# A change to a kernel

A Trainium2 kernel in raw Bass. Each change is traced through the code before it is run; then its result is given, and at the end why.

## The inputs

From the reference program:

~~~python
kernel_name = 'mk_early_fusion_embed_d1_tok_img512_r4_51fb14'
~~~

The reference program's inputs, by name, type and shape:

~~~text
x: float32 [64, 3, 196, 196]
x_txt: int32 [64, 32]
L0_tok_W: float32 [128, 588]
L0_tok_b: float32 [128]
L0_tok_token: float32 [1, 128]
L0_tok_pos: float32 [197, 128]
L0_txt_emb2: float32 [25000, 128]
L0_txt_emb3: float32 [25000, 128]
L0_txt_emb4: float32 [25000, 128]
L0_attn_w: float32 [511]
L0_attn_uv_w: float32 [128, 640]
L0_attn_o_w: float32 [256, 128]
L0_attn_gamma: float32 [2, 128]
L0_attn_beta: float32 [2, 128]
L0_attn_g: float32 []
L0_attn_res_scale: float32 [128]
L0_ffn_gate_w: float32 [8, 128]
L0_ffn_gate_b: float32 [8]
L0_ffn_sw1: float32 [2, 512, 128]
L0_ffn_sb1: float32 [2, 512]
L0_ffn_sw2: float32 [2, 128, 512]
L0_ffn_sb2: float32 [2, 128]
L0_ffn_rw1: float32 [8, 512, 128]
L0_ffn_rb1: float32 [8, 512]
L0_ffn_rw2: float32 [8, 128, 512]
L0_ffn_rb2: float32 [8, 128]
~~~

## The kernel

This version passes the check below. Parts that the changes do not touch are left out, as marked.

~~~python
from collections import namedtuple
from contextlib import ExitStack
import numpy as np
import concourse.bass as bass
from concourse import mybir
FP32 = mybir.dt.float32
FP16 = mybir.dt.float16
I32 = mybir.dt.int32
U32 = mybir.dt.uint32
ALU = mybir.AluOpType
ACT = mybir.ActivationFunctionType
AXX = mybir.AxisListType.X
P = 128
IMGS, CHANNELS, SIDE, GRID = 64, 3, 196, 14
# ... lines 15 to 20 left out
PAIRS = IMGS // 2
# ... lines 22 to 26 left out
NCH = 2 * IMGS
# ... lines 28 to 32 left out
EXPERTS, SHARED, F = 8, 2, 512
# ... lines 34 to 44 left out
TOKENS = IMGS * SEQ
TILE = 256
TILE_CH = TILE // P
TILES = (2 * TOKENS + EXPERTS * (TILE - 1)) // TILE
WORDS = -(-TILES // 4)
# ... lines 50 to 52 left out
EARLY_PAIRS = 18
LATE_PAIRS = PAIRS - EARLY_PAIRS
# ... lines 55 to 65 left out
Done = namedtuple("Done", "t_out r_out centred exps tagged again_out scattered ws_done top_kept slots_up mid_ready sil routed lg_read w_late b2_up")
# ... lines 67 to 76 left out
def pair_loop(eng, step, lo, hi):
    for i in range(lo, hi):
        step(i, i % 2)
def build(nc, xmain, xrest, tokw_main, tokw_rest, txt, tokb, token, pos, emb2, emb3, emb4,
          w_rel, uv_w, o_w, gamma, beta, g, res, gate_w, gate_b, ffn_w, ffn_b1, shared_b2, routed_b2, out):
    x2t_dram = nc.dram_tensor("x2t_dram", [PAIRS, P, PAIR_COLS], FP32).ap()
# ... lines 83 to 85 left out
    with ExitStack() as keep:
        def sbuf(name, shape, dt=FP32):
            return keep.enter_context(nc.sbuf_tensor(name, shape, dt))
        bank = [keep.enter_context(nc.psum_tensor(f"bank{b}", [P, 512], FP32)) for b in range(8)]
        acc = sbuf("acc", [P, NCH, HID])
# ... lines 91 to 93 left out
        ident = sbuf("ident", [P, P])
        top8 = sbuf("top8", [P, NCH, 8])
        slot_2nd = sbuf("slot_2nd", [P, NCH], U32)
        tag_2nd = sbuf("tag_2nd", [P, NCH, 2])
# ... lines 98 to 105 left out
        attend, done = embed_and_attend(
            nc, keep, bank, acc, w_shared, w_routed, b1, ident, top8, slot_2nd, tag_2nd, region_at, next_at, ones, b2, shared_col, x_cols, row_bufs, slot_1st,
            xmain, xrest, tokw_main, tokw_rest, txt, tokb, token, pos, emb2, emb3, emb4, w_rel, uv_w, o_w, gamma, beta, g, res,
            gate_w, gate_b, ffn_w, ffn_b1, shared_b2, routed_b2, x2t_dram, x2r_dram, slots_dram)
        experts = experts_and_combine(
            nc, keep, done, bank, acc, w_shared, w_routed, b1, ident, top8, slot_2nd, tag_2nd, region_at, next_at, ones, b2, shared_col, x_cols,
# ... lines 112 to 133 left out
def embed_and_attend(nc, keep, bank, acc, w_shared, w_routed, b1, ident, top8, slot_2nd, tag_2nd, region_at, next_at, ones, b2, shared_col,
# ... lines 135 to 137 left out
    with ExitStack() as ctx:
        def sb(name, shape, dt=FP32):
            return ctx.enter_context(nc.sbuf_tensor(name, shape, dt))
# ... lines 141 to 189 left out
        token_1st = sb("token_1st", [P, NCH])
# ... lines 191 to 208 left out
        b2_space = acc[:, NCH - 32:NCH, :].rearrange("p c d -> p (c d)")
# ... lines 210 to 220 left out
        centred, exps = sem("centred"), sem("exps")
# ... lines 222 to 249 left out
        ws_hi, ws_done, top_kept = sem("ws_hi"), sem("ws_done"), sem("top_kept")
# ... lines 251 to 275 left out
        def again_chunks(i):
            return [(k, c) for k, at in enumerate(AGAIN_STEPS) for c in range(4) if at[c] == i]
# ... lines 278 to 284 left out
        def sync(sp, between):
# ... lines 286 to 350 left out
            between(sp)
# ... lines 352 to 355 left out
        def gpsimd(pool, between):
            pool.memset(rel[:, :, :], 0.0).then_inc(zeroed, 1)
            pool.memset(ident[:, :], 0.0).then_inc(const_p, 1)
            pool.wait_ge(const_p, 1)
            pool.affine_select(out=ident[:, :], in_=ident[:, :], compare_op=ALU.not_equal, fill=1.0,
                               base=0, pattern=[[-1, P]], channel_multiplier=1).then_inc(tables, 1)
            for c, (at, _) in enumerate(CHUNKS):
                pool.iota(token_1st[:, c:NCH:2], pattern=[[2 * SEQ, IMGS]], base=2 * at, channel_multiplier=2,
                          allow_small_or_imprecise_dtypes=True).then_inc(const_p, 1)
                pool.iota(tag_2nd[:, c:NCH:2, 0], pattern=[[2 * SEQ, IMGS]], base=2 * at + 1, channel_multiplier=2,
# ... lines 366 to 381 left out
            def gather_text(grp):
# ... lines 383 to 389 left out
                for n, table in enumerate((emb2, emb3)):
                    pool.indirect_dma_start(
                        out=emb[:, n, :], out_offset=None, in_=table,
                        in_offset=bass.IndirectOffsetOnAxis(ap=hash_now[:, n:n + 1], axis=0)).then_inc(emb_in, 16)
            def gather_last(grp):
                pool.indirect_dma_start(
                    out=emb[:, 2, :], out_offset=None, in_=emb4,
                    in_offset=bass.IndirectOffsetOnAxis(ap=hash_now[:, 2:3], axis=0)).then_inc(emb_in, 16)
# ... lines 398 to 404 left out
            def split_w(i):
                pool.wait_ge(ws_hi, i + 1)
                pool.tensor_tensor(block_on_chip(i, 1), stage[:, 0:WBLOCK], block_on_chip(i, 0),
                                   ALU.subtract).then_inc(ws_done, 1)
            def scatter_rows(b, g, buf, chunks=range(4)):
# ... lines 410 to 412 left out
                for c in chunks:
                    m = CHUNKS[c % 2][1]
                    at = buf % 2 * 4 + c
                    pool.indirect_dma_start(
                        out=slots_dram, in_=rows_1st[0:m, buf, c, :], in_offset=None,
                        out_offset=bass.IndirectOffsetOnAxis(ap=slot_1st[0:m, buf // 2, at:at + 1], axis=0)
                    ).then_inc(scattered[buf], 16)
            def scatter_again(k, c):
                if c == 0:
                    pool.wait_ge(tagged, k + 1)
                m = CHUNKS[c % 2][1]
                pool.indirect_dma_start(
                    out=slots_dram, in_=rows_again[again_buf(k)][0:m, c, :], in_offset=None,
                    out_offset=bass.IndirectOffsetOnAxis(ap=slot_2nd[0:m, 4 * k + c:4 * k + c + 1], axis=0)
                ).then_inc(again_out[again_buf(k)], 16)
            def sum_biases(n):
# ... lines 429 to 437 left out
                elif n == 3:
                    pool.tensor_tensor(b2_low[:, :], b2_in[:, 1, :], b2_low[:, :], ALU.subtract).then_inc(b2_up, 1)
                elif n == 4:
                    pool.tensor_tensor(b2[:, :], b2[:, :], b2_low[:, :], ALU.add).then_inc(b2_up, 1)
            def keep_top(b):
                pool.wait_ge(top_ready, 8 * (b + 1))
                settle(pool)
                pool.tensor_copy(top8[:, bass.ds(4 * b, 4), :], mx8[:, b % 2]).then_inc(top_kept, 1)
            def front_powers(n, parity):
                pool.wait_ge(var_ready, 2 * n + 2)
                if reaches(n, 2):
                    pool.wait_ge(xa_ready, n - 1)
                pool.tensor_tensor(rstd[:, parity], var[:, :, :], powers[:, :, :], ALU.pow).then_inc(rstd_ready, 1)
            def mid_powers(i):
                pool.wait_ge(var2_ready, i + 1)
                if reaches(i, 1):
                    pool.wait_ge(x2_ready, i)
                pool.tensor_tensor(rstd2[:, :], var2[:, :], powers[:, 0, :], ALU.pow).then_inc(rstd2_ready, 1)
            def step(i, p, j, q):
                last_ahead = p == 0 and (not isinstance(j, int) or 0 <= j + 2 < IMGS // 4)
                text_ahead = p == 1 and (not isinstance(j, int) or 0 <= j + 3 < IMGS // 4)
                if PAIRS - 3 <= i < PAIRS:
                    end_step(i, j, q)
                    return
                if exists(i - 3):
                    keep_top(i - 3)
                if i == PAIRS + 2:
                    between(pool)
                if exists(i - 4):
                    scatter_rows(i - 4, j - 2, q)
                if text_ahead:
                    gather_text(j + 3)
                if last_ahead:
# ... lines 471 to 482 stand in the diff
                    sum_biases(i - 2)
            def end_step(i, j, q):
                keep_top(i - 3)
                scatter_rows(i - 4, j - 2, q, range(0, 2))
                if i == PAIRS - 1:
                    mid_powers(i)
                scatter_rows(i - 4, j - 2, q, range(2, 4))
                if i < PAIRS - 1:
                    mid_powers(i)
                for k, c in again_chunks(i):
                    scatter_again(k, c)
            gather_text(0)
            gather_last(0)
            sum_text(0)
            pool.wait_ge(w_in, 16 * N_W)
            steps(pool, step)
        def vector(dve, between):
            own = Own(dve, setup_v)
            for b in range(FIRST_BANKS):
                own.did(dve.memset(bank[b][:, :], 0.0))
            dve.wait_ge(txt_in, 16)
            own.did(dve.tensor_copy(tsh[:, :, :], tshi[:, :, :]))
            own.wait()
            own.did(dve.scalar_tensor_tensor(out=hsh[:, 0, :], in0=tsh[:, 1, :], scalar=float(BASE),
                                             in1=tsh[:, 0, :], op0=ALU.mult, op1=ALU.add))
            for n in (1, 2):
                own.wait()
                own.did(dve.scalar_tensor_tensor(out=hsh[:, n, :], in0=tsh[:, n + 1, :],
# ... lines 511 to 528 left out
            dve.tensor_tensor(hashes[:, :, :], hsh[:, :, :], hq[:, :, :], ALU.subtract).then_inc(hashed, 1)
# ... lines 530 to 536 left out
            own.did(dve.tensor_copy(hT[:, :, :, 0:1].rearrange("p s i o -> p (s i) o"),
                                    tokbt[:, 1:2].rearrange("p (o t) -> p o t", t=1).to_broadcast([P, 4, 1])))
            def xnT_low(n, parity):
                dve.wait_ge(xnT_hi, n + 1)
                dve.tensor_tensor(xnT[:, parity, 1, :], tr2_bank[:, 0:PAIR_SEQ], xnT[:, parity, 0, :],
                                  ALU.subtract).then_inc(xnT_ready, 1)
            def halves_low(b, buf):
                dve.wait_ge(rows_hi, b + 1)
                dve.tensor_tensor(rows_16[:, buf, :, HID:2 * HID], x2_rows[:, :, :], rows_16[:, buf, :, 0:HID],
                                  ALU.subtract).then_inc(rows_ready, 1)
            def assemble(n, parity):
# ... lines 548 to 550 left out
                dve.tensor_tensor(hT[:, parity, :, 1:1 + PATCHES],
                                  tokb_bank[:, 0:PAIR_PATCHES].rearrange("p (i n) -> p i n", i=2),
                                  posb[:, 1:1 + PATCHES].rearrange("p (o n) -> p o n", o=1)
                                  .to_broadcast([P, 2, PATCHES]), ALU.add).then_inc(hT_ready, 1)
            def norm_stats(k, src, stats, mv, sem, done):
# ... lines 556 to 562 left out
                last.then_inc(done, 1)
# ... lines 564 to 566 left out
            def front_norm(n, parity):
# ... lines 568 to 572 left out
                for c in range(4):
                    last = dve.tensor_scalar(xn[:, c, :], hn[:, parity, c, :], mv[:, c, 0:1], scl[:, c:c + 1],
                                             ALU.subtract, ALU.mult)
# ... lines 576 to 588 left out
            def residual(n, parity):
                dve.wait_ge(xa_ready, n + 1)
                part = acc[:, bass.ds(4 * n, 4), :]
                dve.tensor_tensor(part, xa[:, parity], resb[:, :].rearrange("p (o d) -> p o d", o=1)
                                  .to_broadcast([P, 4, HID]), ALU.mult).then_inc(scaled_ready, 1)
# ... lines 594 to 631 left out
            def top(b, parity):
                dve.wait_ge(lg_done, b + 1)
                if reaches(b, 2):
                    dve.wait_ge(top_kept, b - 1)
                dve.tensor_tensor(lgs[:, :, :], tr2_bank[:, LOGITS_AT:LOGITS_AT + 4 * EXPERTS].rearrange("p (c e) -> p c e", c=4),
                                  gateb[:, :].rearrange("p (o e) -> p o e", o=1).to_broadcast([P, 4, EXPERTS]),
# ... lines 638 to 646 left out
            def choose(g):
# ... lines 648 to 651 left out
                dve.tensor_tensor(hot[:, :, :, :],
                                  expert_no[:, :].rearrange("p (o q e) -> p o q e", o=1, q=1)
                                  .to_broadcast([P, GROUP, 2, EXPERTS]),
                                  mi8[:, :, :, 0:2].rearrange("p a c (k o) -> p (a c) k o", o=1)
                                  .to_broadcast([P, GROUP, 2, EXPERTS]), ALU.is_equal).then_inc(chosen, 1)
                dve.wait_ge(chosen, g + 1)
                dve.tensor_tensor(both[:, :, :], hot[:, :, 0, :], hot[:, :, 1, :], ALU.add).then_inc(both_up, 1)
            def slots(g, half, used):
# ... lines 660 to 664 left out
                dve.tensor_tensor(place[:, :, :], cols[:, 0:GROUP, :],
                                  next_at[:, :].rearrange("p (o e) -> p o e", o=1).to_broadcast([P, GROUP, EXPERTS]),
# ... lines 667 to 669 left out
                dve.tensor_tensor(picked[:, :, :, :],
                                  place[:, :, :].rearrange("p c (o e) -> p c o e", o=1).to_broadcast([P, GROUP, 2, EXPERTS]),
                                  hot[:, :, :, :], ALU.mult).then_inc(routed, 1)
                dve.wait_ge(routed, 3 * g + 3)
                with nc.allow_low_precision(reason="each sum has one whole number below 2**24 and zeros"):
                    dve.reduce_sum(slot_2nd[:, bass.ds(GROUP * g, GROUP)], picked[:, :, 1, :], axis=AXX)
                    dve.reduce_sum(slot_1st[:, half, :], picked[:, :, 0, :], axis=AXX).then_inc(slots_up, 1)
            def step(i, p, j, q):
# ... lines 678 to 709 left out
                if i == AGAIN_AT - 2:
                    dve.wait_ge(top_kept, AGAIN)
                    dve.tensor_tensor(tag_2nd[:, 0:4 * AGAIN, 1], top8[:, 0:4 * AGAIN, 1], top8[:, 0:4 * AGAIN, 0],
                                      ALU.subtract).then_inc(centred, 1)
# ... lines 714 to 742 left out
                    slots(j - 1, (j - 1) % 2, 64 * ((j - 1) // 2))
                else:
                    top(i - 2, p)
            def uvw_low():
                dve.wait_ge(uvw_hi, 1)
                dve.wait_ge(tables, 2)
                dve.scalar_tensor_tensor(out=uvw16[:, 1, :], in0=uvw[:, :], scalar=gs[:, 0:1], in1=uvw16[:, 0, :],
                                         op0=ALU.mult, op1=ALU.subtract).then_inc(uvw_ready, 1)
                dve.tensor_copy(gate16[:, 0, :], gatew[:, :]).then_inc(uvw_ready, 1)
                dve.wait_ge(uvw_ready, 2)
                dve.tensor_tensor(gate16[:, 1, :], gatew[:, :], gate16[:, 0, :], ALU.subtract).then_inc(uvw_ready, 1)
            own.wait()
            steps(dve, step, PAIRS - 1)
            b = PAIRS - 1
            halves_low(b - 1, (b - 1) % ROW_BUFS)
            middle(b)
            mid_variance(b)
            between(dve, 0)
            mid_shift(b)
            top(b - 2, 1)
            choose(GROUPS - 2)
            between(dve, 1)
            slots(GROUPS - 2, 0, 16 * (b - 3))
            between(dve, 2)
            halves_low(b, b % ROW_BUFS)
            between(dve, 3)
            between(dve, 4)
            top(b - 1, 0)
            between(dve, 5)
# ... lines 772 to 777 stand in the diff
            act.activation(silu_first[:, :], ident[:, 0:1], ACT.Silu)
            act.wait_ge(w_in, 16 * N_W)
            act.wait_ge(setup_v, BANKS_UP)
            act.wait_ge(tables, 2)
            act.activation(uvw16[:, 0, :], uvw[:, :], ACT.Copy, scale=gs[:, 0:1]).then_inc(uvw_hi, 1)
            def copy_text(grp):
                act.wait_ge(txt_done, grp + 1)
                if not (isinstance(grp, int) and grp == 0):
                    act.wait_ge(tr1_done, 2 * grp)
                act.activation(hT[:, :, :, 1 + PATCHES:SEQ],
                               tr1_bank[:, 0:P].rearrange("p (s i n) -> p s i n", s=2, i=2),
                               ACT.Copy).then_inc(txt_copied, 1)
            def copy_h(n, parity):
                act.wait_ge(tr1_done, n + 1)
                if reaches(n, 2):
                    act.wait_ge(residual_ready, n - 1)
                act.activation(hn[:, parity], tr1_bank[:, :].rearrange("p (c d) -> p c d", c=4),
                               ACT.Copy).then_inc(hn_ready, 1)
            def copy_xnT(n, parity):
                act.wait_ge(tr2_done, n + 1)
                if reaches(n, 2):
                    act.wait_ge(uv_done, 5 * n - 5)
                act.activation(xnT[:, parity, 0, :], tr2_bank[:, 0:PAIR_SEQ], ACT.Copy).then_inc(xnT_hi, 1)
            def uv(i, parity, r):
                src = uv_bank[(parity + r) % 2]
                later = reaches(i, 1)
                act.wait_ge(uv_done, 5 * i + r + 1)
                if r == 0:
                    if later:
# ... lines 807 to 851 left out
            def step(i, p, j, q):
# ... lines 853 to 889 left out
                if i == AGAIN_AT - 1:
                    act.wait_ge(centred, 1)
                    act.activation(tag_2nd[:, 0:4 * AGAIN, 1], tag_2nd[:, 0:4 * AGAIN, 1], ACT.Exp).then_inc(exps, 1)
            def tag_again(k):
                if k == 0:
                    act.wait_ge(exps, 1)
# ... lines 896 to 899 left out
            between(act, 0)
            second_norm(b - 1, (b - 1) % ROW_BUFS)
            halves_hi(b - 1, (b - 1) % ROW_BUFS)
            between(act, 1)
            between(act, 2)
            second_norm(b, b % ROW_BUFS)
            between(act, 3)
            halves_hi(b, b % ROW_BUFS)
            between(act, 4)
        def tensor(pe, between):
            def text(grp):
# ... lines 911 to 913 left out
                pe.transpose(tr1_bank[:, 0:P], esum[:, :], ident[:, :]).then_inc(txt_done, 1)
# ... lines 915 to 925 left out
            def to_rows(n, parity, grp):
# ... lines 927 to 930 left out
                for img in range(2):
                    for c, (at, rows) in enumerate(CHUNKS):
                        q = 2 * img + c
                        last = pe.transpose(tr1_bank[0:rows, q * HID:(q + 1) * HID],
                                            hT[:, parity, img, at:at + rows], ident[:, :])
                last.then_inc(tr1_done, 1)
            def to_columns(src, done):
                for img in range(2):
                    for c, (at, rows) in enumerate(CHUNKS):
                        last = pe.transpose(tr2_bank[:, img * SEQ + at:img * SEQ + at + rows],
                                            src[0:rows, 2 * img + c, :], ident[0:rows, 0:rows])
                last.then_inc(done, 1)
# ... lines 943 to 966 left out
            def rank(g):
# ... lines 968 to 972 left out
                for c in range(GROUP):
                    rows = CHUNKS[c % 2][1]
                    n = GROUP + 1 - c
                    pe.matmul(cols[:, c:, :], ones[0:rows, :], both[0:rows, c:c + 1, :].to_broadcast([rows, n, EXPERTS]),
# ... lines 977 to 1088 left out
            for _ in range(WARM):
                pe.transpose(tr1_bank[:, 0:P], ident[:, :], ident[:, :])
# ... lines 1091 to 1094 left out
            between(pe, 0)
            av(b, 0)
            av(b, 1)
            between(pe, 1)
# ... lines 1099 to 1101 left out
            between(pe, 2)
            rank(GROUPS - 2)
            between(pe, 3)
            logits(b - 1, 0)
            between(pe, 4)
            between(pe, 5)
            between(pe, 6)
            between(pe, 7)
            logits(b, 1)
            between(pe, 8)
            rank(GROUPS - 1)
            between(pe, 9)
    done = Done(t_out, r_out, centred, exps, tagged, again_out, scattered, ws_done, top_kept, slots_up, mid_ready, sil, routed, lg_read, w_late, b2_up)
    return {"sync": sync, "gpsimd": gpsimd, "vector": vector, "scalar": scalar, "tensor": tensor}, done
class SharedExperts:
    NG = SHARED * NF
    NJ = NG // 2
    def __init__(self, nc, keep, tag, first, count, flip, up_bank, down_bank, acc, w_shared, b1, out_bias, ident, x_cols, gel, hid, y_cols,
                 x2t_dram, before=None, after=None):
# ... lines 1121 to 1123 left out
        (self.w_hi, self.w_lo), self.b1, self.out_bias, self.ident = w_shared, b1, out_bias, ident
        self.x_cols, self.gel, self.hid, self.y_cols = x_cols, gel, hid, y_cols
        self.up_bank, self.down_bank, self.before = up_bank, down_bank, before
        self.after = after
        self.xt_in = after.xt_in if after else [sem(f"xt_in{n}") for n in range(2)]
        self.up_done, self.down_done = sem("up_done"), sem("down_done")
        self.gel_ready, self.hid_ready, self.acc_done = sem("gel_ready"), sem("hid_ready"), sem("acc_done")
        self.past = after.count if after else 0
        self.hid_hi = after.hid_hi if after else sem("hid_hi")
        self.y_copied = after.y_copied if after else sem("y_copied")
        self.turned = after.turned if after else sem("turned")
# ... lines 1135 to 1149 left out
    def up(self, pe, k, parity, f):
        if f == 0:
            came = len(range(parity, self.after.count, 2)) if self.after else 0
# ... lines 1153 to 1161 left out
    def gelu(self, act, k, f):
        act.wait_ge(self.up_done, self.NG * k + f + 1)
        if f % 2 == 0 and not (isinstance(k, int) and k == 0 and f < 4):
            act.wait_ge(self.hid_ready, self.NJ * k + f // 2 - 1)
        act.activation(self.gel[:, f // 2 % 2, f % 2, :], self.up_dst(k, f), ACT.Gelu,
                       bias=self.b1[:, f:f + 1]).then_inc(self.gel_ready, 1)
    def split(self, dve, k, parity, j):
        half = (parity + self.flip) % 2
        dve.wait_ge(self.gel_ready, self.NG * k + 2 * j + 2)
        if not (isinstance(k, int) and k < 2) and j == 0:
            dve.wait_ge(self.down_done, k - 1)
        hi, lo = self.hid[:, half, 0, 2 * j:2 * j + 2, :], self.hid[:, half, 1, 2 * j:2 * j + 2, :]
        dve.tensor_copy(hi, self.gel[:, j % 2]).then_inc(self.hid_hi, 1)
        dve.wait_ge(self.hid_hi, self.NJ * (self.past + k) + j + 1)
        dve.tensor_tensor(lo, self.gel[:, j % 2], hi, ALU.subtract).then_inc(self.hid_ready, 1)
# ... lines 1177 to 1180 left out
    def down(self, pe, k, j, img=None):
# ... lines 1182 to 1186 left out
        pe.wait_ge(self.hid_ready, self.NJ * k + j + 1)
# ... lines 1188 to 1195 left out
        if j == self.NJ - 1:
# ... lines 1197 to 1200 left out
            act.wait_ge(self.turned, self.past + k)
        at = self.span(img)
        act.activation(self.y_cols[:, at], self.result(k, img)[:, at], ACT.Identity, bias=self.out_bias).then_inc(self.y_copied, 1)
    def turn(self, pe, k, img=None):
        pe.wait_ge(self.y_copied, self.past + k + 1 + (img or 0))
        dst = self.result(k, img)
        for i in range(2) if img is None else (img,):
            for c, (at, n) in enumerate(CHUNKS):
                q = 2 * i + c
                last = pe.transpose(dst[0:n, q * HID:(q + 1) * HID], self.y_cols[:, i * SEQ + at:i * SEQ + at + n], self.ident[:, :])
        last.then_inc(self.turned, 1)
    def accumulate(self, dve, k, img=None):
        dve.wait_ge(self.turned, self.past + k + 1 + (img or 0))
        at, n = (0, 4) if img is None else (2 * img, 2)
        first = 4 * (self.first + k) + at
        part = self.acc[:, first:first + n, :]
        dve.tensor_tensor(part, part, self.result(k, img)[:, at * HID:(at + n) * HID].rearrange("p (c d) -> p c d", c=n),
                          ALU.add).then_inc(self.acc_done, 1)
def experts_and_combine(nc, keep, done, bank, acc, w_shared, w_routed, b1, ident, top8, slot_2nd, tag_2nd, region_at, next_at, ones, b2, shared_col,
                        x_cols, row_bufs, x2t_dram, x2r_dram, slots_dram, y_dram, out):
    LAG = 2
    ROWS_BUFS, TILE_BUFS, Y_BUFS, Y_TILES = 4, 8, 5, 8
    assert TILES <= NCH
    with ExitStack() as ctx:
        def sb(name, shape, dt=FP32):
            return ctx.enter_context(nc.sbuf_tensor(name, shape, dt))
        def sem(name):
            return keep.enter_context(nc.semaphore(name))
# ... lines 1229 to 1234 stand in the diff
        zeros = sb("zeros", [P, EXPERTS])
        weight_1st = sb("weight_1st", [P, NCH])
        tiles_i = sb("tiles_i", [P, EXPERTS], I32)
        tiles_f = sb("tiles_f", [P, EXPERTS])
        ends = sb("ends", [P, EXPERTS])
        jump = sb("jump", [P, EXPERTS])
        fill_at = sb("fill_at", [P, EXPERTS], I32)
        tile_e = sb("tile_e", [P, 2 + 4 * WORDS])
        word_f = sb("word_f", [P, WORDS])
        experts_word = sb("experts_word", [P, WORDS], I32)
        base_f = sb("base_f", [P, TILES])
        tile_base = sb("tile_base", [P, TILES], I32)
        expd = scratch[:, 0:1024].rearrange("p (c e) -> p c e", e=8)
        place = scratch[:, 1024:2048].rearrange("p (c e) -> p c e", e=EXPERTS)
        picked = scratch[:, 2048:3072].rearrange("p (c e) -> p c e", e=EXPERTS)
        y = scratch[:, :].rearrange("p (b i c w) -> p b i c w", b=Y_BUFS, i=2, c=2)
        rows_s = row_bufs
        gel_s = gel_all[:, 0:4 * PAIR_SEQ].rearrange("p (j f n) -> p j f n", j=2, f=2)
        hid_s = hid_all[:, :].rearrange("p (s h f n) -> p s h f n", s=2, h=2, n=PAIR_SEQ)
        gel = gel_all[:, :].rearrange("p (s f n) -> p s f n", s=2, f=NF)
        hid = hid_all[:, 0:4 * 2 * NF * TILE].rearrange("p (s h f n) -> p s h f n", s=4, h=2, f=NF)
        tags = sb("tags_r", [P, TILE_BUFS, TILE_CH, 2])
        y_cols = sb("y_cols", [P, PAIR_SEQ])
        xT = sb("xT_r", [P, TILE_BUFS, 2, TILE], FP16)
        slots_16 = slots_dram.bitcast(FP16)
        y_sb = sb("y_sb", [P, Y_TILES, TILE_CH, HID])
        y_row = sb("y_row", [P, Y_TILES, TILE_CH], U32)
        down_bank = bank[5:7]
        up_bank = ((bank[1], bank[3]), (bank[4], bank[7]))
        set_up, own_s = sem("set_up"), sem("own_s")
        centred, exps, tagged = done.centred, done.exps, done.tagged
        tables_up = sem("tables_up")
        scratch_up, scaled, filled = sem("scratch_up"), sem("scaled"), sem("filled")
# ... lines 1268 to 1278 left out
        early = SharedExperts(nc, keep, "a", 0, EARLY_PAIRS, EARLY_PAIRS % 2, up_bank[0] + up_bank[1], down_bank, acc, w_shared, b1, shared_col[:, 0:1], ident, x_cols,
                              gel_s, hid_s, y_cols, x2t_dram, before=done)
        late = SharedExperts(nc, keep, "b", EARLY_PAIRS, LATE_PAIRS, 1, up_bank[0] + up_bank[1], down_bank, acc, w_shared, b1, shared_col[:, 0:1], ident, x_cols,
                             gel_s, hid_s, y_cols, x2t_dram, after=early)
        NG, NJ = SharedExperts.NG, SharedExperts.NJ
# ... lines 1284 to 1286 left out
        def spread(ap, n):
            return ap.rearrange("p (o e) -> p o e", o=1).to_broadcast([P, n, EXPERTS])
        def repeat(ap, n):
            return ap.rearrange("p (c o) -> p c o", o=1).to_broadcast([P, n, EXPERTS])
        def reaches(t, n):
            return not (isinstance(t, int) and t < n)
        def combined(k, half):
            slot, first = 2 * k + half, 4
            per = (PAIRS - 2) / (2 * LATE_PAIRS - first)
            return range(int(per * max(slot - first, 0)), int(per * max(slot - first + 1, 0)))
# ... lines 1297 to 1312 left out
        def tiles(eng, step):
            for t in range(TILES):
                step(t, t % 8, t // 4)
        def sync_between(sp):
            sp.wait_ge(done.again_out[0], 64 * (1 + uses(0, 2, AGAIN - 1)))
            for k in range(2):
                sp.wait_ge(done.t_out[k], 16)
                early.load(sp, k, k)
        def sync(sp):
            def load_rows(n):
# ... lines 1323 to 1325 left out
                else:
                    sp.wait_ge(done.scattered[b], 64 * PAIRS // ROW_BUFS)
                    sp.wait_ge(done.r_out[b], 16 * PAIRS // ROW_BUFS)
# ... lines 1329 to 1343 left out
            def load_y(i):
                b = i % Y_BUFS
                if i == 0:
                    sp.wait_ge(scratch_up, 1)
# ... lines 1348 to 1354 left out
            for n in range(PAIRS - AGAIN):
# ... lines 1356 to 1360 left out
                if 12 <= n < 12 + EXPERTS:
                    sp.wait_ge(tables_up, 3)
# ... lines 1363 to 1366 left out
            sp.wait_ge(done.again_out[1], 64 * uses(1, 2, AGAIN - 1))
            for t in range(TILES):
                load_tile(t)
                if t == TILE_BUFS - 1:
                    sp.wait_ge(early.up_done, NG * EARLY_PAIRS)
                    late.load(sp, 0, 0)
                    late.load(sp, 1, 1)
            for s in range(Y_TILES):
                sp.wait_ge(y_out[s], 16 * TILE_CH * uses(s, Y_TILES, TILES))
# ... lines 1376 to 1382 left out
        def gpsimd_between(pool):
            pool.memset(fill[:, :, :], 0.0).then_inc(filled, 1)
            pool.wait_ge(filled, 1)
            pool.memset(fill[:, :, HID:HID + 1], UNUSED).then_inc(filled, 1)
            pool.iota(tile_no[:, :], pattern=[[1, TILES]], base=0, channel_multiplier=0,
                      allow_small_or_imprecise_dtypes=True).then_inc(set_up, 1)
            pool.memset(zeros[:, :], 0.0).then_inc(set_up, 1)
        def gpsimd(pool):
            def scatter_rows(n):
                b = n % ROWS_BUFS
                pool.wait_ge(tagged, AGAIN + n + 1)
                for c in range(4):
                    m = CHUNKS[c % 2][1]
                    at = 4 * (AGAIN + n) + c
                    pool.indirect_dma_start(
                        out=slots_dram, in_=rows_s[0:m, b, c, :], in_offset=None,
                        out_offset=bass.IndirectOffsetOnAxis(ap=slot_2nd[0:m, at:at + 1], axis=0)
                    ).then_inc(scattered[b], 16)
            def scatter_y(t):
                s = t % Y_TILES
                pool.wait_ge(row_set, t + 1)
                pool.wait_ge(y_ready, t + 1)
                for c in range(TILE_CH):
                    pool.indirect_dma_start(
                        out=y_dram, in_=y_sb[:, s, c, :], in_offset=None,
                        out_offset=bass.IndirectOffsetOnAxis(ap=y_row[:, s, c:c + 1], axis=0),
                        bounds_check=2 * TOKENS - 1, oob_is_err=False).then_inc(y_out[s], 16)
            def sum_y(i):
                b = i % Y_BUFS
                pool.wait_ge(y_in[b], 32 * (i // Y_BUFS + 1))
                for c, (at, n) in enumerate(CHUNKS):
# ... lines 1414 to 1421 stand in the diff
                sum_y(i)
        def scalar_between(act, part):
            if part == 0:
                act.wait_ge(done.w_late, 16)
            for f in (range(0, 1), range(1, 3), range(3, 6), range(6, NG), range(0))[part]:
                early.gelu(act, 0, f)
            if part == 4:
                act.wait_ge(done.t_out[0], 32)
                early.load(act, 2, 0)
                for f in range(6):
                    early.gelu(act, 1, f)
                act.wait_ge(done.b2_up, B2_STEPS)
                early.copy_out(act, 0)
                for f in range(6, NG):
                    early.gelu(act, 1, f)
                act.wait_ge(done.t_out[1], 32)
                early.load(act, 3, 1)
        def scalar(act):
            def tag_rows(n, b):
                act.wait_ge(rows_in[b], 4 * (n - b) + 16)
                at = 4 * (AGAIN + n)
# ... lines 1443 to 1449 stand in the diff
                        for n in due(2 * i - 6 + f // 4):
                            if 0 < n < PAIRS - AGAIN:
                                tag_rows(n, n % ROWS_BUFS)
                early.copy_out(act, i - 1)
                if i + 2 < EARLY_PAIRS:
                    early.load(act, i + 2, i % 2)
            pair(2)
            act.wait_ge(centred, 2)
            act.activation(tag_2nd[:, 4 * AGAIN:, 1], expd[:, 4 * AGAIN:, 1], ACT.Exp).then_inc(exps, 1)
# ... lines 1459 to 1465 stand in the diff
            def out_y(t, s8):
                act.wait_ge(down_done, t + 1)
                if reaches(t, Y_TILES):
                    act.wait_ge(y_out[s8], 2 * TILE_CH * (t - s8))
                for c in range(TILE_CH):
                    last = act.activation(y_sb[:, s8, c, :], down_bank[s8 % 2][:, c * HID:(c + 1) * HID], ACT.Copy,
                                          scale=tags[:, s8, c, 1:2])
                last.then_inc(y_ready, 1)
            def gelu(t, s8, e, half):
                act.wait_ge(up_done, 2 * t + half + 1)
                if reaches(t, 2):
                    act.wait_ge(hid_ready, t - 1)
                for f in (2 * half, 2 * half + 1):
                    act.activation(gel[:, s8 % 2, f, :], up_bank[s8 % 2][half][:, (f % 2) * TILE:(f % 2 + 1) * TILE],
                                   ACT.Gelu, bias=of_expert(b1, SHARED * NF + f, NF, 1, e)).then_inc(gel_ready, 1)
            def step(t, s8, four):
                if s8 % 4 == 0:
                    experts.load(four)
                e = experts.of(s8 % 4, NF)
                gelu(t, s8, e, 0)
                gelu(t, s8, e, 1)
                if reaches(t, LAG):
# ... lines 1488 to 1493 stand in the diff
            out_y(TILES - 2, (TILES - 2) % 8)
            act.wait_ge(hid_ready, TILES)
            def scale_y(i):
                act.wait_ge(summed[i % Y_BUFS], 32 * (i // Y_BUFS + 1))
                for c in range(4):
                    part = y[:, i % Y_BUFS, c // 2, c % 2, 0:HID]
                    last = act.activation(part, part, ACT.Copy, scale=weight_1st[:, 4 * i + c:4 * i + c + 1])
                last.then_inc(scaled, 1)
            for k in range(LATE_PAIRS):
                for f in range(NG):
                    late.gelu(act, k, f)
                    if k == 0 and f == 3:
                        out_y(TILES - 1, (TILES - 1) % 8)
                    if f % 4 == 3:
                        for i in combined(k, f // 4):
                            scale_y(i)
                if k > 0:
                    late.copy_out(act, k - 1)
                if k + 2 < LATE_PAIRS:
                    late.load(act, k + 2, k % 2)
            for i in range(PAIRS - 2, PAIRS):
                scale_y(i)
            for img in range(2):
                late.copy_out(act, LATE_PAIRS - 1, img)
        def vector_pair(dve, i, parity):
            for j in range(NJ):
                early.split(dve, i, parity, j)
                if j == 1:
                    early.accumulate(dve, i - 2)
        def vector_between(dve, part):
            early.split(dve, part // NJ, part // NJ, part % NJ)
        def vector(dve):
            own = Own(dve, own_s)
            def after(instruction):
                own.did(instruction)
# ... lines 1529 to 1546 stand in the diff
            after(dve.tensor_scalar(tiles_i[:, :], totals[:, :], float(TILE - 1), None, ALU.add))
            after(dve.tensor_scalar(tiles_i[:, :], tiles_i[:, :], TILE.bit_length() - 1, None, ALU.arith_shift_right))
            after(dve.tensor_copy(tiles_f[:, :], tiles_i[:, :]))
            dve.wait_ge(set_up, N_SET)
            own.did(dve.tensor_scalar(jump[:, :], tiles_f[:, :], -float(TILE), float(REGION), ALU.mult, ALU.add))
            after(dve.tensor_tensor_scan(ends[:, :], tiles_f[:, :], zeros[:, :], 0.0, ALU.add, ALU.add))
            dve.tensor_tensor(fill_at[:, :], totals[:, :], region_at[:, :], ALU.add).then_inc(tables_up, 1)
            pair(4, 0)
            past = picked[:, 0:TILES, :]
            own.did(dve.memset(tile_e[:, :], 0.0))
            after(dve.tensor_tensor(past, repeat(tile_no[:, :], TILES), spread(ends[:, :], TILES), ALU.is_ge))
            own.did(dve.tensor_tensor(place[:, 0:TILES, :], past, spread(jump[:, :], TILES), ALU.mult))
            after(dve.reduce_sum(tile_e[:, 2:2 + TILES], past, axis=AXX))
            pair(5, 1)
            after(dve.reduce_sum(base_f[:, :], place[:, 0:TILES, :], axis=AXX))
            own.did(dve.tensor_scalar(tile_e[:, 2:2 + TILES], tile_e[:, 2:2 + TILES], float(EXPERTS - 1), None, ALU.min))
            after(dve.scalar_tensor_tensor(out=base_f[:, :], in0=tile_no[:, :], scalar=float(TILE), in1=base_f[:, :],
                                           op0=ALU.mult, op1=ALU.add))
            dve.tensor_scalar(tile_base[:, :], base_f[:, :], float(SPARE), None, ALU.min).then_inc(tables_up, 1)
            after(dve.tensor_copy(word_f[:, :], tile_e[:, 0:4 * WORDS:4]))
            for n in range(1, 6):
                after(dve.scalar_tensor_tensor(out=word_f[:, :], in0=tile_e[:, n:n + 4 * WORDS - 3:4], scalar=float(EXPERTS ** n),
                                               in1=word_f[:, :], op0=ALU.mult, op1=ALU.add))
# ... lines 1570 to 1575 stand in the diff
                    dve.wait_ge(y_out[s8], 2 * TILE_CH * (t - s8))
                dve.tensor_copy(y_row[:, s8, :], tags[:, s8, :, 0]).then_inc(row_set, 1)
            def split(t, s8):
                s = s8 % 4
                dve.wait_ge(gel_ready, NF * t + NF)
                if reaches(t, 4):
                    dve.wait_ge(down_done, t - 3)
                else:
                    dve.wait_ge(early.down_done, EARLY_PAIRS - (1 if t < 3 else 0))
                dve.tensor_copy(hid[:, s, 0], gel[:, s8 % 2]).then_inc(hid_hi, 1)
# ... lines 1586 to 1595 stand in the diff
                if i >= EARLY_PAIRS:
                    dve.wait_ge(late.acc_done, i - EARLY_PAIRS + 1 + (i == PAIRS - 1))
                part = acc[:, 4 * i:4 * i + 4, :]
                dve.tensor_tensor(part, part, y[:, i % Y_BUFS].rearrange("p i c w -> p (i c) w")[:, :, 0:HID],
                                  ALU.add).then_inc(added, 1)
            dve.wait_ge(down_done, TILES - 2)
            for k in range(LATE_PAIRS):
                for j in range(NJ):
                    if k == 1 and j == 0:
                        dve.wait_ge(down_done, TILES)
                    late.split(dve, k, k % 2, j)
                    if k > 1 and j == 1:
                        late.accumulate(dve, k - 2)
                    if j % 2 == 1:
                        for i in combined(k, j // 2):
                            add_y(i)
            late.accumulate(dve, LATE_PAIRS - 2)
            add_y(PAIRS - 2)
            for img in range(2):
                late.accumulate(dve, LATE_PAIRS - 1, img)
            add_y(PAIRS - 1)
        def tensor_pair(pe, i, parity, parts=range(NG)):
            for f in parts:
                early.up(pe, i, parity, f)
                if f % 2 == 1:
                    early.down(pe, i - 1, f // 2)
                if f == 1:
                    early.turn(pe, i - 2)
        def tensor_between(pe, part):
            if part == 0:
                pe.wait_ge(done.ws_done, SHARED_BLOCKS)
# ... lines 1627 to 1652 left out
        def tensor(pe):
            def pair(i, parity):
                tensor_pair(pe, i, parity)
            pair_loop(pe, pair, 3, EARLY_PAIRS)
# ... lines 1657 to 1668 left out
            def down(t, s8, n):
# ... lines 1670 to 1674 left out
                else:
                    pe.wait_ge(early.acc_done, EARLY_PAIRS)
                dst = down_bank[s8 % 2][:, 0:TILE_CH * HID]
                pe.matmul(dst.rearrange("p (c d) -> p c d", d=HID), ones[:, :],
                          b2[:, bass.ds(e, HID)].rearrange("p (c d) -> p c d", c=1).to_broadcast([P, TILE_CH, HID]),
# ... lines 1680 to 1690 left out
            def step(t, s8, four):
# ... lines 1692 to 1697 left out
                if t == 0:
                    early.turn(pe, EARLY_PAIRS - 1)
# ... lines 1700 to 1703 left out
            pe.wait_ge(tables_up, 3)
            pe.wait_ge(done.lg_read, PAIRS)
            pe.wait_ge(done.slots_up, GROUPS)
            pe.wait_ge(done.ws_done, WBLOCKS)
            pe.wait_ge(done.b2_up, B2_STEPS)
            early.down(pe, EARLY_PAIRS - 1, 0)
            early.turn(pe, EARLY_PAIRS - 2)
            early.down(pe, EARLY_PAIRS - 1, 1)
            for j in range(2, NJ):
                early.down(pe, EARLY_PAIRS - 1, j)
            pe.wait_ge(early.gel_ready, NG * EARLY_PAIRS)
            tiles(pe, step)
            down(TILES - 2, (TILES - 2) % 8, (TILES - 2) % 4)
            pe.wait_ge(gel_ready, NF * TILES)
            for f in range(4):
                late.up(pe, 0, 0, f)
            down(TILES - 1, (TILES - 1) % 8, (TILES - 1) % 4)
            for f in range(4, NG):
                late.up(pe, 0, 0, f)
            pe.wait_ge(y_ready, TILES)
# ... lines 1724 to 1730 left out
            for j in range(NJ):
                late.down(pe, LATE_PAIRS - 1, j, 0)
            late.turn(pe, LATE_PAIRS - 2)
            for j in range(NJ):
# ... lines 1735 to 1739 left out
def layouts(x, x_txt, L0_tok_W, L0_tok_b, L0_tok_token, L0_tok_pos, L0_txt_emb2, L0_txt_emb3,
# ... lines 1741 to 1750 left out
    arrays = {
# ... lines 1752 to 1755 left out
        "txt": np.stack([np.pad(np.asarray(x_txt), ((0, 0), (k, 0)))[:, :TEXT].reshape(16, 4, TEXT)
                         .transpose(1, 2, 0).reshape(P, 16) for k in range(4)], axis=1),
# ... lines 1758 to 1772 left out
        "ffn_w": np.concatenate([w1.transpose(2, 0, 1).reshape(P, -1),
                                 w2.transpose(0, 2, 1).reshape(ALL_EXPERTS, NF, P, HID).transpose(2, 0, 1, 3)
                                 .reshape(P, -1)], axis=1),
# ... lines 1776 to 1791 left out
~~~

## The check

Each version is built for the chip and then run in the instruction-level simulator with its race detector on. The run must end, and the outputs must be finite and agree with the reference within bounds. A version can fail by a data race, a semaphore race, a deadlock, NaN or inf, wrong values, a read of memory that it has not written, or a refusal by the build. The simulator fills memory that was never written with NaN and refuses most reads of bytes that still belong to an earlier tile.

## Change 1, to the kernel above

~~~diff
--- before.py
+++ after.py
@@ -471,12 +471,16 @@
                     gather_last(j + 2)
                 if 0 <= i < WBLOCKS:
                     split_w(i)
-                for k, c in again_chunks(i):
-                    scatter_again(k, c)
+                if p == 0:
+                    for k, c in again_chunks(i):
+                        scatter_again(k, c)
                 if exists(i):
                     mid_powers(i)
                 if exists(i + 3):
                     front_powers(i + 3, 1 - p)
+                if p == 1:
+                    for k, c in again_chunks(i):
+                        scatter_again(k, c)
                 if last_ahead:
                     sum_text(j + 2)
                 if isinstance(i, int) and 2 <= i < 2 + B2_STEPS:
@@ -772,6 +776,7 @@
             between(dve, 6)
             top(b, 1)
             choose(GROUPS - 1)
+            between(dve, 7)
             slots(GROUPS - 1, 1, 16 * (b - 3))
         def scalar(act, between):
             act.wait_ge(tables, 1)
@@ -1229,6 +1234,7 @@
         gel_all = sb("gel_all", [P, 2 * NF * TILE])
         hid_all = sb("hid_all", [P, 2 * 2 * SharedExperts.NG * PAIR_SEQ], FP16)
         scratch = sb("scratch", [P, Y_BUFS * 1024])
+        gelu_first = sb("gelu_first", [P, 1])
         tile_no = sb("tile_no", [P, TILES])
         fill = sb("fill", [P, TILE_CH, ROW])
         totals = sb("totals", [P, EXPERTS])
@@ -1414,8 +1420,6 @@
                     pool.dma_start(y[0:n, b, :, c, 0:HID], y_v[i, at:at + n, :, HID:], accum_op=ALU.add).then_inc(summed[b], 16)
             for n in range(PAIRS - AGAIN):
                 scatter_rows(n)
-            pool.wait_ge(tables_up, 3)
-            pool.memset(scratch[:, :], 0.0).then_inc(scratch_up, 1)
             for t in range(TILES):
                 scatter_y(t)
             for i in range(PAIRS):
@@ -1443,7 +1447,7 @@
                 act.activation(rows_s[:, b, :, HID:], tag_2nd[:, at:at + 4, :], ACT.Copy).then_inc(tagged, 1)
             def pair(i):
                 def due(slot):
-                    return range(1 + 7 * slot // 8, 1 + 7 * (slot + 1) // 8)
+                    return range(1 + 7 * slot // 9, 1 + 7 * (slot + 1) // 9)
                 for f in range(NG):
                     early.gelu(act, i, f)
                     if f % 4 == 2:
@@ -1459,7 +1463,6 @@
             for parity in range(2):
                 act.wait_ge(done.t_out[parity], 16 * PAIRS // 2)
             act.wait_ge(exps, 2)
-            act.activation(expd, expd, ACT.Exp).then_inc(exps, 1)
             tag_rows(0, 0)
             for i in range(3, EARLY_PAIRS):
                 pair(i)
@@ -1488,6 +1491,8 @@
                     out_y(t - LAG, (s8 - LAG) % 8)
             experts = Experts(act)
             act.wait_ge(tables_up, 3)
+            act.activation(expd, expd, ACT.Exp).then_inc(exps, 1)
+            act.activation(gelu_first[:, :], ident[:, 0:1], ACT.Gelu)
             early.copy_out(act, EARLY_PAIRS - 1)
             act.wait_ge(early.hid_ready, NJ * EARLY_PAIRS)
             tiles(act, step)
@@ -1529,18 +1534,13 @@
                 own.wait()
             def pair(i, parity):
                 vector_pair(dve, i, parity)
-            early.split(dve, 1, 1, NJ - 1)
-            for j in range(NJ - 1):
+            for j in range(NJ):
                 early.split(dve, 2, 0, j)
                 if j == 1:
                     early.accumulate(dve, 0)
-            dve.wait_ge(done.top_kept, PAIRS)
-            dve.tensor_tensor(expd, top8[:, :, :], top8[:, :, 0:1].to_broadcast([P, NCH, 8]),
-                              ALU.subtract).then_inc(centred, 1)
-            early.split(dve, 2, 0, NJ - 1)
-            dve.wait_ge(exps, 3)
-            after(dve.reduce_sum(weight_1st[:, :], expd, axis=AXX))
-            dve.reciprocal(weight_1st[:, :], weight_1st[:, :])
+                    dve.wait_ge(done.top_kept, PAIRS)
+                    dve.tensor_tensor(expd, top8[:, :, :], top8[:, :, 0:1].to_broadcast([P, NCH, 8]),
+                                      ALU.subtract).then_inc(centred, 1)
             pair(3, 1)
             dve.wait_ge(done.slots_up, GROUPS)
             after(dve.tensor_tensor(totals[:, :], next_at[:, :], region_at[:, :], ALU.subtract))
@@ -1570,6 +1570,9 @@
             dve.tensor_copy(experts_word[:, :], word_f[:, :]).then_inc(tables_up, 1)
             pair_loop(dve, pair, 6, EARLY_PAIRS)
             early.accumulate(dve, EARLY_PAIRS - 2)
+            dve.wait_ge(exps, 3)
+            after(dve.reduce_sum(weight_1st[:, :], expd, axis=AXX))
+            dve.reciprocal(weight_1st[:, :], weight_1st[:, :]).then_inc(scratch_up, 1)
             def y_rows(t, s8):
                 dve.wait_ge(tile_in[s8], 4 * (t - s8) + 32)
                 if reaches(t, Y_TILES):
@@ -1586,10 +1589,10 @@
                 dve.wait_ge(hid_hi, t + 1)
                 dve.tensor_tensor(hid[:, s, 1], gel[:, s8 % 2], hid[:, s, 0], ALU.subtract).then_inc(hid_ready, 1)
             def step(t, s8, four):
+                if t == 0:
+                    early.accumulate(dve, EARLY_PAIRS - 1)
                 split(t, s8)
                 y_rows(t, s8)
-                if t == 0:
-                    early.accumulate(dve, EARLY_PAIRS - 1)
             tiles(dve, step)
             def add_y(i):
                 dve.wait_ge(scaled, i + 1)
~~~

### Trace

1. Hunks in order.
 - gpsimd `step`: for `p == 1`, `scatter_again` moves behind `mid_powers` and `front_powers`.
 - vector tail: `between(dve, 7)` is added between `choose(GROUPS - 1)` and the last `slots`.
 - New tensor `gelu_first` [P, 1].
 - gpsimd: `wait_ge(tables_up, 3)` and the memset of `scratch`, which incremented `scratch_up`, are removed.
 - scalar `due`: 7/8 becomes 7/9.
 - scalar: `Exp` on `expd` (third `exps`) moves behind `tables_up` 3, and a `Gelu` into `gelu_first` is added.
 - vector: `split(1,1,3)` leaves the start, the `expd` subtract moves into pair 2 at j = 1, and the sum and reciprocal of `weight_1st` move behind `accumulate(EARLY_PAIRS - 2)`, with the reciprocal now incrementing `scratch_up`.
 - vector tile `step`: `accumulate(EARLY_PAIRS - 1)` moves before `split(0)`.

2. Pool order. `scatter_again(k, 0)` waits `tagged >= k + 1`. For odd steps the powers now come first. `mid_powers` waits on `var2_ready` and `x2_ready`, `front_powers` on `var_ready` and `xa_ready`; none is a scatter count. The indirect DMAs only issue later in the queue. `end_step` is unchanged, so each chunk is still issued once. No cycle is visible in the printed lines.

3. `between(dve, 7)`. Is it a valid part? F = 512 over 128 gives NF = 4, so NG = 8 and NJ = 4. Part 7 is `split(dve, 1, 1, 3)`, the call removed from the start of `vector`, so `hid_ready` still goes 7, then 8. It waits `gel_ready >= 16`. On scalar, `gelu(1, 6)` waits `hid_ready >= 4 + 3 - 1 = 6`, supplied by parts 0 to 5. `copy_out(0)` comes before it and needs pair 0's down products, fed by parts 0 to 3. The last `rank` on tensor needs `both_up` from `choose`, which precedes part 7. No printed wait in that chain needs the last `slots`. Whether `hid_all` overlays the buffers of `slots` rests on allocations left out.

4. `due`. For i = 2 the slots are -2 and -1, giving n = -1 and 0, both filtered by `0 < n`. For i = 3, slot 0 gives `range(1, 1)`, and slot 1 gives `range(1, 2)`. The last slot is 2·17 - 6 + 1 = 29, with end 1 + 210 // 9 = 24, so n reaches 23; before, the end was 27. Pool waits `tagged >= AGAIN + n + 1` for every n below `PAIRS - AGAIN`, with PAIRS = 32. All are tagged only if AGAIN is at least 8. `AGAIN` is left out, so a hang here is possible but not shown.

5. `expd` and `exps`. The DVE subtract waits `top_kept >= PAIRS`, and then increments `centred`. Scalar finishes pair 2 before `wait_ge(centred, 2)`, and DVE issues that increment inside pair 2, so there is no circle between them. Pool reaches the last `keep_top` at i = PAIRS + 2 without a printed need for pair 2. The third `exps` now follows `tables_up >= 3`, which DVE raises in three steps before its pair 6. DVE waits `exps >= 3` only after pair 17 and `accumulate(16)`. Turn 16 on tensor needs `copy_out(16)`, issued in scalar's pair 17, before the moved Exp. That order is satisfiable. `expd` occupies columns 0:1024, while `place` and `picked` lie above it, so the later Exp does not touch live table data.

6. `accumulate(17)` before `split(0)`. It waits `turned >= 18`. Tensor issues `early.turn(17)` at its t = 0, and that needs `copy_out(17)`, which scalar issues before `tiles`. The first tile `down` comes LAG = 2 steps later, so the turn is not shown to need `split(0)`.

7. `scratch_up` from the reciprocal. Does it order all earlier scratch users before `load_y`? The reads of `place`, `picked` and `expd` go through `after(...)`, which waits for completion, and the Exp is covered by `exps >= 3`. The reciprocal itself reads `weight_1st` after `after(reduce_sum)`. So the ordering is sound. Scalar's later read of `weight_1st` goes through `scratch_up`, the load, `y_in` and `summed`.

8. The removed memset also gave values. Who writes the bytes `y` reads now? `scratch` is 5 · 1024 = 5120 fp32 columns, and `y` views it as 5 buffers of 2 · 2 · 256. `sum_y` accumulates into `y[0:n, b, :, c, 0:HID]`, with n taken from `CHUNKS`. PATCHES is 196, the text part is 128 / 4 = 32, so SEQ = 1 + 196 + 32 = 229. Two chunks cannot both have 128 rows, so at least one has n < 128. The body of `load_y` is left out, but a chunk of n token rows fills n partitions.

9. The readers take all partitions: `part = y[:, i % Y_BUFS, c // 2, c % 2, 0:HID]` in `scale_y`, and `y[:, i % Y_BUFS]` in `add_y`. Rows n to 127 of a short chunk need a writer. For buffer 0 that is `expd`, all partitions of 0:1024. For buffers 1 and 2: TILES = (29312 + 2040) // 256 = 122, so `place` fills 1024 to 1999 and `picked` 2048 to 3023. The last read blocks there are 1792 to 1919 and 2816 to 2943, so both are covered.

10. Buffers 3 and 4 are columns 3072 to 5119. No printed line in this stage writes them outside rows 0:n before `scale_y` reads them. `scale_y(3)` is therefore the first read of spare rows that nothing wrote under `scratch`; the removed `memset(scratch[:, :], 0.0)` was their only printed writer before that read. Those bytes are never-written NaN or leftovers of the attention stage's tensors, whose `ExitStack` has closed. Do results depend on them? `acc` takes them only in spare partitions, so stored rows likely stay right; the read itself is what the check refuses.

11. `gelu_first`: ScalarE writes one SBUF column, `ident` was complete from `tables`, and nobody reads the result. Its 4 bytes per partition are little.

12. Ranking: the unwritten spare rows of `y` buffers 3 and 4 are met on every schedule, at the fourth `scale_y`. A shortage of tagged rows would come earlier but rests on an unseen constant. The doubt is that leftover finite bytes there might be accepted, since those rows do not reach the output. The forecast is a refused read of memory not written under this tensor.

Verdict before the run: it reads memory that it has not written, or goes out of bounds (chance of passing: 42 in 100).

### Result

The version read memory that it had not written, or went out of bounds.

~~~text
RuntimeError: Attempt to read data for sbuf tensor scratch (id: 100) accessed memory that's potentially conflicting with
  - uT (line 140, 
~~~

## Trying a fix

Step 10 names this fault: the cut message has `scratch` read over bytes still held by `uT`, as the spare rows of `y` buffers 3 and 4 would be. A full-partition write of columns 3072 to 5119 must precede `scratch_up`; DVE, which now raises it, can supply one.

~~~diff
--- before.py
+++ after.py
@@ -1572,4 +1572,5 @@
             early.accumulate(dve, EARLY_PAIRS - 2)
             dve.wait_ge(exps, 3)
+            after(dve.memset(scratch[:, 3 * 1024:], 0.0))
             after(dve.reduce_sum(weight_1st[:, :], expd, axis=AXX))
             dve.reciprocal(weight_1st[:, :], weight_1st[:, :]).then_inc(scratch_up, 1)
~~~

The `after` call completes the memset before `scratch_up` rises, so every `y` load and spare-row read follows it. Live `expd`, `place` and `picked` lie below column 3072, and no count that another engine waits for changes, nor any space. The remaining risk is an attention-stage access to the overlaid bytes that `exps`, `top_kept` and `turned` do not order before DVE, or a race elsewhere in the change that the early stop hid. Passing is likely. Chance of passing: 83 in 100.

The patched version passed the check.

The run confirms that a writer for those columns cures the fault; the patched version was not run on a chip, and no run tested the other hunks alone. "Live `expd`, `place` and `picked`" is too wide: in the printed lines only `expd` is still to be read there for its values; the bytes of all three are read again later, as spare rows of `y`. `after` around the memset orders more than needed: `own.did` would do, since the sum's `after` follows.

## Why change 1 failed

The rule that decides the case comes from the check as stated: most reads of bytes that still belong to an earlier tile are refused, this one among them, whether or not the value reaches an output. Before the change, the whole-tensor memset on Pool raised `scratch_up`, for which `load_y` waits, so all spare rows held zeros before the first load. The reciprocal kept the signal but supplied no such bytes.

On a chip (not run) likely only the checker objects: the Trainium skill's VectorE page makes each partition an independent lane, so leftovers stay in spare rows of `acc`. The final store is left out.

The trace in hindsight. The forecast was right. Steps 8 to 10 decided it, and they hold: row counts, then the columns that `expd`, `place` and `picked` cover, then buffers 3 and 4. The result settles the doubt in step 12: leftover bytes are refused even where they likely do not reach the output. The patched version keeps 7/9 in `due` and passes, so the possible shortage of tags in step 4 is no fault; that step rested on the left-out `AGAIN`. Step 3 left an overlay open, and the pass shows no fault from it; step 8 rested on the unprinted `load_y` body. Step 7 is inexact: the product into `place` reads `picked` through `own.did`, not `after`; the next `after` waits for it, so the conclusion stands. The cut message names neither the reading instruction nor the columns: the patch bears out the columns, but not that `scale_y(3)` is the first refused read.

To carry over. When a clearing memset is removed, compare, partitions and columns together, what the remaining writers cover with what later reads take, especially where row counts fall below 128.
